# A change to a kernel

A Trainium2 kernel in raw Bass. Each change is traced through the code before it is run; then its result is given, and at the end why.

## The inputs

From the reference program:

~~~python
kernel_name = 'mk_gnn_resnorm_d1_gnn_r32_cc2a6d'
~~~

The reference program's inputs, by name, type and shape:

~~~text
x: float32 [3125, 32]
src: int32 [100000]
dst: int32 [100000]
edge_attr_3: float32 [100000, 3]
L0_gnn_stn1_w: float32 [125, 1, 64]
L0_gnn_stn1_b: float32 [64]
L0_gnn_stn2_w: float32 [125, 64, 64]
L0_gnn_stn2_b: float32 [64]
L0_gnn_stn3_w: float32 [64, 64]
L0_gnn_stn3_b: float32 [64]
L0_gnn_stn4_w: float32 [64, 3]
L0_gnn_stn4_b: float32 [3]
L0_gnn_conv_w: float32 [125, 32, 32]
L0_gnn_conv_b: float32 [32]
~~~

## The kernel

This version passes the check below. Parts that the changes do not touch are left out, as marked.

~~~python
import concourse.bass as bass
from concourse import mybir
from contextlib import ExitStack
F32 = mybir.dt.float32
BF16 = mybir.dt.bfloat16
I32 = mybir.dt.int32
ALU = mybir.AluOpType
ACT = mybir.ActivationFunctionType
AX = mybir.AxisListType
P = 128
N, FIN, FH = 3125, 32, 64
E, D = 100000, 3
KS = 5
K = KS ** D
NT = -(-N // P)
EP, ET = 125, E // 125
Q = 32
OV0 = NT * P
BT = 2 * NT
assert -(-E // Q) <= NT * P
TPB = P // (P // Q)
ST = BT * TPB
W = 8
A0, VALID, COL, ROW, CLO, CHI = 0, 3, 4, 5, 6, 7
HX = FH + FIN
BIG = 3.0e38
class Chain:
    def __init__(self, eng, sem):
        self.eng, self.sem, self.base, self.n = eng, sem, 0, 0
    def did(self, ins):
        ins.then_inc(self.sem, 1)
        self.n += 1
        return self.sem, self.base + self.n
    def need(self, ticket):
        self.eng.wait_ge(*ticket)
    def turn(self, start, it, per):
        self.base, self.n = start + it * per, 0
    def close(self, start, turns, per):
        assert self.n == per, (self.n, per)
        self.base, self.n = start + turns * per, 0
    def now(self):
        return self.base + self.n
def hold(eng, sem, value, held):
    eng.wait_ge(sem, value)
    eng.sem_inc(held, 1)
def spline_net(nc, x, src, dst, attr, w1, b1, w2, b2, w3, b3, w4, b4, wc, bc, out, dbg):
    with ExitStack() as ctx:
        def sb(name, shape, dt=F32, c=ctx):
            return c.enter_context(nc.sbuf_tensor(name, shape, dt))
        def ps(name, shape, dt=F32, c=ctx):
            return c.enter_context(nc.psum_tensor(name, shape, dt))
        def sem(name):
            return ctx.enter_context(nc.semaphore(name))
        slots = nc.dram_tensor("slots", (P * ST, W), F32, kind=dbg).ap()
        held = {e: sem(f"held_{e}") for e in ("pe", "act", "dve", "pool", "sp")}
        iota = sb("iota", [P, P])
        pid = sb("pid", [P, 1])
        npid = sb("npid", [P, 1])
# ... lines 59 to 73 stand in the diff
        ovn, ov_lo, ov_hi = sb("ovn", [P, NT]), sb("ov_lo", [P, NT]), sb("ov_hi", [P, NT])
        ovn_i, ov_i = sb("ovn_i", [P, NT], I32), sb("ov_i", [P, NT], I32)
        inv_degree = sb("inv_degree", [P, NT])
        of_block = sb("of_block", [P, P // Q])
        up_c, down_c, up_floor, down_floor = [sb(n, [P, D, KS]) for n in ("up_c", "down_c", "up_floor", "down_floor")]
        table = nc.dram_tensor("table", (NT * P, HX), F32, kind="Internal").ap()
        x_slots = nc.dram_tensor("x_slots", (P, ST * FIN), F32, kind="Internal").ap()
        t_nodes = nc.dram_tensor("t_nodes", (NT * P, D), F32, kind="Internal").ap()
# ... lines 82 to 99 stand in the diff
    SC = 40
    SN, CN = ET // SC, SC // C
# ... lines 102 to 116 left out
    before = sb("before", [P, ET + 1, NT], F32, ab)
# ... lines 118 to 121 left out
    hi_sum = sb("hi_sum", [P, NT], F32, ab)
    src_in, dst_in, attr_in, cleared = sem("src_in"), sem("dst_in"), sem("attr_in"), sem("cleared")
    zero_ready, const_ready, hot_ready, hist_ready = sem("zero_ready"), sem("const_ready"), sem("hot_ready"), sem("hist_ready")
    hist_free, dve_a, pool_a, over_ready, pre_ready = sem("hist_free"), sem("dve_a"), sem("pool_a"), sem("over_ready"), sem("pre_ready")
    with ExitStack() as pa:
# ... lines 127 to 155 left out
        def _(dve):
# ... lines 157 to 186 left out
            for h in range(NT):
                last = ch.did(nc.vector.tensor_tensor_scan(before[:, 1:ET + 1, h], onescan[:, :], before[:, 1:ET + 1, h],
# ... lines 189 to 198 left out
            nc.vector.tensor_copy(over[:, :], over_i[:, :]).then_inc(over_ready, 1)
            dve.wait_ge(pre_ready, 1)
# ... lines 201 to 206 stand in the diff
                                                      in1=over_ps[:, 0:NT], op0=ALU.add, op1=ALU.add))
            ch.need(t)
        @block.tensor
        def _(pe):
            pe.sem_inc(hist_ready, 2)
            with pe.Fori(0, GN // 2) as it:
                for u in range(2):
# ... lines 214 to 216 left out
                    for j in range(G):
                        last = nc.tensor.matmul(hist[:, u, j * NT:(j + 1) * NT], hot_lo[:, u, j], hot_hi[:, u, j],
# ... lines 219 to 239 left out
    away = sb("away", [P, C, P], F32, ab)
    junk = sb("junk", [EP, C, P], F32, ab)
    hi_mask = sb("hi_mask", [EP, C, NT], F32, ab)
    masked = sb("masked", [EP, C, 2, NT], F32, ab)
# ... lines 244 to 254 left out
    part = sb("part", [EP, 3, SC], F32, ab)
    cols_ready, bc_ready, hot_t_ready, found_ready, lookup_free = [sem(n) for n in (
        "cols_ready", "bc_ready", "hot_t_ready", "found_ready", "lookup_free")]
# ... lines 258 to 261 left out
        lo_bc = ps("lo_bc", [P, C, P], F32, pb)
# ... lines 263 to 400 left out
def hats(ch, at, shape, hat_consts, up, down, hat, valid):
    up_c, down_c, up_floor, down_floor = [c[:, :, :].unsqueeze(1).to_broadcast(shape) for c in hat_consts]
    wide = at.unsqueeze(3).to_broadcast(shape)
    v = ch.eng
    a = ch.did(v.tensor_tensor(up[:, :, :, :], wide, up_c, ALU.subtract))
    b = ch.did(v.tensor_tensor(down[:, :, :, :], down_c, wide, ALU.subtract))
    ch.need(a)
    ch.did(v.tensor_tensor(up[:, :, :, :], up[:, :, :, :], up_floor, ALU.max))
    ch.need(b)
    b = ch.did(v.tensor_tensor(down[:, :, :, :], down[:, :, :, :], down_floor, ALU.max))
    ch.need(b)
    a = ch.did(v.tensor_tensor(hat[:, :, :, :], up[:, :, :, :], down[:, :, :, :], ALU.min))
    ch.need(a)
    return ch.did(v.tensor_tensor(hat[:, :, 0, :], hat[:, :, 0, :], valid.unsqueeze(2).to_broadcast([P, TPB, KS]), ALU.mult))
HATS = 6
def first_layer(nc, sb, ps, sem, held, g):
    rec, slots, blocks = g["rec"], g["slots"], g["blocks"]
    PIECES = 5
    with ExitStack() as c:
        up, down = sb("up1", [P, TPB, D, KS], F32, c), sb("down1", [P, TPB, D, KS], F32, c)
        hat = sb("hat1", [P, TPB, D, KS], F32, c)
        hat01 = sb("hat01_1", [P, 2, TPB, KS * KS], F32, c)
        hat2 = sb("hat2_1", [P, 2, TPB, P // Q, KS], F32, c)
        sums = sb("sums", [KS * KS, P // Q, TPB, KS], F32, c)
        sum_ps = ps("sum_ps", [P, 2, 512], F32, c)
        row_ps = ps("row_ps", [P, 512], F32, c)
# ... lines 427 to 432 stand in the diff
            s = slots.rearrange("(p t) c -> p t c", p=P)
            sp.dma_start(g["wt1"][:, :], g["w1"].rearrange("(a b) i f -> a (b i f)", b=KS)).then_inc(w_in, 16)
            step = ST // PIECES
            for i in range(PIECES):
                sp.dma_start(rec[:, i * step:(i + 1) * step, :], s[:, i * step:(i + 1) * step, :]).then_inc(rec_in, 16)
            for q in range(P // Q):
# ... lines 439 to 446 stand in the diff
            for to, of, n in (("bt1", "b1", FH), ("bt2", "b2", FH), ("btc", "bc", FIN), ("bt4", "b4", D)):
                sp.dma_start(g[to][:, :], g[of].unsqueeze(0).to_broadcast([P, n])).then_inc(small_in, 16)
            sp.wait_ge(const_done, 1)
# ... lines 450 to 459 stand in the diff
            ch.did(nc.vector.reciprocal(g["inv_degree"][:, :], g["inv_degree"][:, :]))
            nc.vector.memset(g["of_block"][:, :], 0.0)
# ... lines 462 to 467 left out
            for q in range(P // Q):
                t = ch.did(nc.vector.memset(g["of_block"][q * Q:(q + 1) * Q, q:q + 1], 1.0))
# ... lines 470 to 476 stand in the diff
                    e = bass.ds(c * TPB, TPB)
                    t = hats(ch, rec[:, e, A0:A0 + D], [P, TPB, D, KS], g["hat_consts"], up, down, hat, rec[:, e, VALID])
                    dve.wait_ge(sum_ready, c + 1)
# ... lines 480 to 482 left out
                    ch.need(t)
                    nc.vector.tensor_tensor(hat01[:, u].rearrange("p t (a b) -> p t a b", a=KS),
# ... lines 485 to 492 stand in the diff
            ch.need(t)
            t = ch.did(nc.vector.tensor_copy(g["ov_lo"][:, :], g["ov_i"][:, :]))
# ... lines 495 to 497 left out
            ch.did(nc.vector.tensor_copy(g["ov_hi"][:, :], g["ov_i"][:, :]))
        @block.tensor
# ... lines 500 to 506 stand in the diff
                    for j in range(TPB):
                        h, jj = divmod(j, TPB // 2)
# ... lines 509 to 530 stand in the diff
        spread = sb("ov_spread_" + name, [P, 2, NT, F], F32, c)
        node = sb("node_" + name, [P, NT, F], F32, c)
        pos = sb("node_pos_" + name, [P, NT, F], F32, c)
        neg = sb("node_neg_" + name, [P, NT, F], F32, c)
        stat = sb("stat_" + name, [P, 3, NT], F32, c)
        eps = sb("eps_" + name, [P, 1], F32, c)
        add_ps = ps("add_ps_" + name, [P, 4 * 512], F32, c)
        s_spread, s_added, s_dve, s_neg, s_exp, s_out = [sem(n + name) for n in (
            "spread_ready_", "added_", "dve_g_", "neg_ready_", "exp_ready_", "out_stored_")]
        per_bank = 512 // F
        final = []
        banks = [(h, min(h + per_bank, NT)) for h in range(0, NT, per_bank)]
        block = c.enter_context(nc.Block())
        @block.vector
        def _(dve):
            ch = Chain(nc.vector, s_dve)
            nc.vector.memset(eps[:, :], 1e-5)
            ch.did(nc.vector.tensor_tensor(hot[:, :, :], iota[:, :].unsqueeze(1).to_broadcast([P, NT, P]),
                                           ov_lo[:, :].unsqueeze(2).to_broadcast([P, NT, P]), ALU.is_equal))
# ... lines 550 to 560 stand in the diff
            ch.need(t)
            t = ch.did(nc.vector.tensor_tensor(node[:, :, :], node[:, :, :], inv_degree[:, :].unsqueeze(2).to_broadcast([P, NT, F]), ALU.mult))
            ch.need(t)
# ... lines 564 to 585 left out
            nc.vector.tensor_scalar(stat[:, 1, :], stat[:, 1, :], 1.0 / F, 1e-5, ALU.mult, ALU.add).then_inc(s_neg, 1)
            dve.wait_ge(s_exp, 1)
            t = ch.did(nc.vector.reciprocal(stat[:, 2, :], stat[:, 2, :]))
            ch.need(t)
            ch.did(nc.vector.tensor_tensor(neg[:, :, :], node[:, :, :], stat[:, 2, :].unsqueeze(2).to_broadcast([P, NT, F]), ALU.mult))
# ... lines 591 to 603 stand in the diff
            if out is None:
                nc.scalar.activation(neg[:, :, :], neg[:, :, :], ACT.Exp).then_inc(s_exp, 1)
            else:
                nc.scalar.activation(stat[:, 2, :], stat[:, 1, :], ACT.Sqrt).then_inc(s_exp, 1)
        if out is not None:
            @block.sync
            def _(sp):
                sp.wait_ge(s_dve, final[0])
                full = N // P
# ... lines 613 to 618 stand in the diff
    with nc.Block() as block:
        @block.sync
        def _(sp):
# ... lines 622 to 729 stand in the diff
                            pool.indirect_dma_start(feat[:, u, j, :], None, table,
# ... lines 731 to 755 stand in the diff
            hid_t = sb("hid_t", [FH, NT * P], F32, c)
            pos, neg, act3 = [sb(n, [FH, NT * P], F32, c) for n in ("t_pos", "t_neg", "act3")]
# ... lines 758 to 760 left out
            s_tr, s_trc, s_w3, s_neg, s_exp, s_act3, s_w4, s_dve, s_tsb, s_st, s_st2, s_ov = [sem("t_" + n) for n in (
# ... lines 762 to 812 left out
            def _(pool):
                pool.wait_ge(s_st, 16)
                for o in range(NT):
                    pool.indirect_dma_start(t_sb[:, NT + o, :], None, t_nodes,
                                            bass.IndirectOffsetOnAxis(ap=ovn_i[:, o:o + 1], axis=0)).then_inc(s_ov, 16)
# ... lines 818 to 835 stand in the diff
                def _(sp):
                    for q in range(P // Q):
                        sp.dma_start(t_quad[q:q + 1, :].rearrange("o (b j d) -> o b j d", b=BT, d=D),
                                     t_blocks[q * Q:(q + 1) * Q, :].rearrange("j (b d) -> b j d", d=D).unsqueeze(0)).then_inc(s_quad, 16)
                    sp.wait_ge(s_quad, 64)
                @block.gpsimd
                def _(pool):
# ... lines 843 to 845 left out
                    t = ch.did(nc.gpsimd.affine_select(out=expand[:, :], in_=expand[:, :], compare_op=ALU.is_ge, fill=0.0,
                                                       base=0, pattern=[[1, P]], channel_multiplier=-Q))
# ... lines 848 to 891 stand in the diff
                            ch.need(t)
                            nc.scalar.activation(hot[:, u], away[:, u], ACT.Relu, scale=-1.0, bias=one[:, :]).then_inc(hot_ready, 1)
                @block.vector
# ... lines 895 to 914 stand in the diff
                CW = 480
                block = pc.enter_context(nc.Block())
# ... lines 917 to 940 left out
def kernel(**inputs):
# ... lines 942 to 946 left out
    for name in _INS:
        a = np.ascontiguousarray(inputs[name])
        arrays[f"in_{name}"] = a
        args.append(nc.dram_tensor(f"in_{name}", a.shape, mybir.dt.from_np(a.dtype), kind="ExternalInput").ap())
    args.append(nc.dram_tensor("out", (N, FIN), F32, kind="ExternalOutput").ap())
# ... lines 952 to 954 left out
~~~

## The check

Each version is built for the chip and then run in the instruction-level simulator with its race detector on. The run must end, and the outputs must be finite and agree with the reference within bounds. A version can fail by a data race, a semaphore race, a deadlock, NaN or inf, wrong values, a read of memory that it has not written, or a refusal by the build. The simulator fills memory that was never written with NaN and refuses most reads of bytes that still belong to an earlier tile.

## Change 1, to the kernel above

~~~diff
--- before.py
+++ after.py
@@ -59,15 +59,14 @@
         one = sb("one", [P, 1])
         ident = sb("ident", [P, P])
         deg = sb("deg", [P, NT])
+        pairs = sb("pairs", [P, 1], I32)
         with ExitStack() as ab:
-            place_edges(nc, ab, sb, ps, sem, held, src, dst, attr, slots, iota, pid, npid, one, ident, deg)
+            place_edges(nc, ab, sb, ps, sem, held, src, dst, attr, slots, iota, pid, npid, one, ident, deg, pairs)
         rec = sb("rec", [P, ST, W])
         blocks = sb("blocks", [P, BT, FH])
         hid = sb("hid", [P, NT, FH])
         x_nodes = sb("x_nodes", [P, NT, FIN])
         wt1 = sb("wt1", [KS * KS, KS * FH])
-        wt2 = sb("wt2", [K, FH * FH])
-        wtc = sb("wtc", [K, FIN * FIN])
         wt3, wt4 = sb("wt3", [FH, FH]), sb("wt4", [FH, D])
         bt1, bt2, btc, bt4 = sb("bt1", [P, FH]), sb("bt2", [P, FH]), sb("btc", [P, FIN]), sb("bt4", [P, D])
         bt3 = sb("bt3", [FH, 1])
@@ -82,18 +81,18 @@
         t_blocks = nc.dram_tensor("t_blocks", (P, BT * D), F32, kind="Internal").ap()
         hat_consts = (up_c, down_c, up_floor, down_floor)
         first_layer(nc, sb, ps, sem, held, locals())
-        gather_overflow(nc, sb, ps, sem, held, iota, blocks, ov_lo, ov_hi, inv_degree, bt1, FH, hid, "one")
+        gather_overflow(nc, sb, ps, sem, held, iota, blocks, pairs, ov_lo, ov_hi, inv_degree, bt1, FH, hid, "one")
         to_table(nc, sem, hid, x_nodes, table)
-        conv(nc, sb, ps, sem, held, "two", FH, rec, None, hat_consts, blocks, wt2, table, x_slots)
-        gather_overflow(nc, sb, ps, sem, held, iota, blocks, ov_lo, ov_hi, inv_degree, bt2, FH, hid, "two")
+        conv(nc, sb, ps, sem, held, "two", FH, rec, None, hat_consts, of_block, ident, pairs, blocks, w2, table, x_slots)
+        gather_overflow(nc, sb, ps, sem, held, iota, blocks, pairs, ov_lo, ov_hi, inv_degree, bt2, FH, hid, "two")
         with ExitStack() as c3:
             moved = sb("moved", [P, ST, D], F32, c3)
             t_node(nc, sb, ps, sem, held, hid, wt3, bt3, wt4, bt4, ident, ovn_i, t_nodes, t_blocks,
-                   rec, moved, iota, npid, one)
-            conv(nc, sb, ps, sem, held, "three", FIN, rec, moved, hat_consts, blocks, wtc, None, x_slots)
-        gather_overflow(nc, sb, ps, sem, held, iota, blocks, ov_lo, ov_hi, inv_degree, btc, FIN, None, "three",
+                   rec, moved, iota, npid, one, pairs)
+            conv(nc, sb, ps, sem, held, "three", FIN, rec, moved, hat_consts, of_block, ident, pairs, blocks, wc, None, x_slots)
+        gather_overflow(nc, sb, ps, sem, held, iota, blocks, pairs, ov_lo, ov_hi, inv_degree, btc, FIN, None, "three",
                         x_nodes, out)
-def place_edges(nc, ab, sb, ps, sem, held, src, dst, attr, slots, iota, pid, npid, one, ident, deg):
+def place_edges(nc, ab, sb, ps, sem, held, src, dst, attr, slots, iota, pid, npid, one, ident, deg, pairs):
     G = 20
     GN = ET // G
     C = 8
@@ -201,6 +200,9 @@
             t = ch.did(nc.vector.tensor_tensor_scan(hi_sum[:, :], onescan[:, 0:NT], over_ps[:, NT:2 * NT],
                                                     0.0, ALU.mult, ALU.add))
             ch.need(t)
+            t = ch.did(nc.vector.tensor_scalar(pairs[:, :], hi_sum[:, NT - 1:NT], float(OV0 + 2 * P - 1), None, ALU.add))
+            ch.need(t)
+            ch.did(nc.vector.tensor_scalar(pairs[:, :], pairs[:, :], 8, None, ALU.arith_shift_right))
             t = ch.did(nc.vector.tensor_tensor(over_at[:, :], hi_sum[:, :], over_ps[:, NT:2 * NT], ALU.subtract))
             ch.need(t)
             t = ch.did(nc.vector.scalar_tensor_tensor(out=over_at[:, :], in0=over_at[:, :], scalar=float(OV0 - 1),
@@ -427,6 +429,7 @@
         rec_in, small_in, const_done, w_in = sem("rec_in"), sem("small_in"), sem("const_done"), sem("w_in")
         hats_ready, sum_ready, sums_copied, row_ready, dve_c = [sem(n) for n in (
             "hats_ready", "sum_ready", "sums_copied", "row_ready", "dve_c")]
+        dve_ov = sem("dve_ov")
         block = c.enter_context(nc.Block())
         @block.sync
         def _(sp):
@@ -439,8 +442,6 @@
                 sp.dma_start(g["ovn"][q * Q:(q + 1) * Q, :],
                              s[q * Q, ST // 2:ST, ROW].rearrange("(b j) -> j b", j=TPB),
                              allow_slow_non_contiguous=True).then_inc(small_in, 16)
-            sp.dma_start(g["wt2"][:, :], g["w2"].rearrange("k i o -> k (i o)")).then_inc(small_in, 16)
-            sp.dma_start(g["wtc"][:, :], g["wc"].rearrange("k i o -> k (i o)")).then_inc(small_in, 16)
             sp.dma_start(g["wt3"][:, :], g["w3"]).then_inc(small_in, 16)
             sp.dma_start(g["wt4"][:, :], g["w4"]).then_inc(small_in, 16)
             sp.dma_start(g["bt3"][:, :], g["b3"].unsqueeze(1)).then_inc(small_in, 16)
@@ -450,10 +451,11 @@
             full = N // P
             sp.dma_start(g["x_nodes"][:, 0:full, :], g["x"][0:full * P, :].rearrange("(t p) f -> p t f", p=P)).then_inc(small_in, 16)
             sp.dma_start(g["x_nodes"][0:N - full * P, full, :], g["x"][full * P:N, :]).then_inc(small_in, 16)
-            sp.wait_ge(small_in, 16 * 15)
+            sp.wait_ge(small_in, 16 * 13)
         @block.vector
         def _(dve):
             nc.vector.memset(g["x_nodes"][:, :, :], 0.0).then_inc(const_done, 1)
+            nc.vector.memset(blocks[:, :, :], 0.0).then_inc(const_done, 1)
             ch = Chain(nc.vector, dve_c)
             t = ch.did(nc.vector.tensor_scalar(g["inv_degree"][:, :], g["deg"][:, :], 1.0, None, ALU.max))
             ch.need(t)
@@ -470,7 +472,8 @@
             dve.wait_ge(rec_in, 16 * PIECES)
             ch.need(t)
             start, per = ch.n, 2 * HATS
-            with dve.Fori(0, BT // 2) as it:
+            used = used_pairs(dve, g["pairs"])
+            with dve.Fori(0, BT // 2) as it, dve.If(it < used):
                 ch.turn(start, it, per)
                 for u in range(2):
                     c = it * 2 + u
@@ -485,8 +488,8 @@
                                             hat[:, :, 0, :].unsqueeze(3).to_broadcast([P, TPB, KS, KS]),
                                             hat[:, :, 1, :].unsqueeze(2).to_broadcast([P, TPB, KS, KS]),
                                             ALU.mult).then_inc(hats_ready, 1)
-            ch.close(start, BT // 2, per)
-            dve.wait_ge(small_in, 16 * 15)
+            ch = Chain(nc.vector, dve_ov)
+            dve.wait_ge(small_in, 16 * 13)
             t = ch.did(nc.vector.tensor_copy(g["ovn_i"][:, :], g["ovn"][:, :]))
             ch.need(t)
             t = ch.did(nc.vector.tensor_scalar(g["ov_i"][:, :], g["ovn_i"][:, :], P - 1, None, ALU.bitwise_and))
@@ -500,7 +503,8 @@
         def _(pe):
             pe.sem_inc(sum_ready, 2)
             pe.wait_ge(w_in, 16)
-            with pe.Fori(0, BT // 2) as it:
+            used = used_pairs(pe, g["pairs"])
+            with pe.Fori(0, BT // 2) as it, pe.If(it < used):
                 for u in range(2):
                     c = it * 2 + u
                     hold(pe, hats_ready, c + 1, held["pe"])
@@ -509,22 +513,25 @@
                         last = nc.tensor.matmul(sum_ps[0:KS * KS, h, jj * 20:(jj + 1) * 20], hat01[:, u, j, :],
                                                 hat2[:, u, j].rearrange("p q k -> p (q k)"), start=True, stop=True)
                     last.then_inc(sum_ready, 1)
-                    hold(pe, sums_copied, c * 2 + 1, held["pe"])
+                    hold(pe, sums_copied, c * 3 + 2, held["pe"])
                     for k in range(KS):
                         last = nc.tensor.matmul(row_ps[:, 0:FH], sums[:, :, :, k].rearrange("p q t -> p (q t)"),
                                                 g["wt1"][:, k * FH:(k + 1) * FH], start=(k == 0), stop=(k == KS - 1))
                     last.then_inc(row_ready, 1)
         @block.scalar
         def _(act):
-            with act.Fori(0, BT) as c:
-                act.wait_ge(sum_ready, c + 3)
-                nc.scalar.copy(sums[:, :, 0:TPB // 2, :].rearrange("p q t k -> p t q k"),
-                               sum_ps[0:KS * KS, 0, 0:320].rearrange("p (t q k) -> p t q k", q=P // Q, k=KS))
-                nc.scalar.copy(sums[:, :, TPB // 2:TPB, :].rearrange("p q t k -> p t q k"),
-                               sum_ps[0:KS * KS, 1, 0:320].rearrange("p (t q k) -> p t q k", q=P // Q, k=KS)).then_inc(sums_copied, 1)
-                hold(act, row_ready, c + 1, held["act"])
-                nc.scalar.copy(blocks[:, bass.ds(c, 1), :].rearrange("p t f -> p (t f)"), row_ps[:, 0:FH]).then_inc(sums_copied, 1)
-def gather_overflow(nc, sb, ps, sem, held, iota, blocks, ov_lo, ov_hi, inv_degree, bias, F, hid, name, x_nodes=None, out=None):
+            act.wait_ge(const_done, 2)
+            used = used_pairs(act, g["pairs"])
+            with act.Fori(0, BT // 2) as it, act.If(it < used):
+                for u in range(2):
+                    c = it * 2 + u
+                    act.wait_ge(sum_ready, c + 3)
+                    for h in range(2):
+                        nc.scalar.copy(sums[:, :, h * (TPB // 2):(h + 1) * (TPB // 2), :].rearrange("p q t k -> p t q k"),
+                                       sum_ps[0:KS * KS, h, 0:320].rearrange("p (t q k) -> p t q k", q=P // Q, k=KS)).then_inc(sums_copied, 1)
+                    hold(act, row_ready, c + 1, held["act"])
+                    nc.scalar.copy(blocks[:, bass.ds(c, 1), :].rearrange("p t f -> p (t f)"), row_ps[:, 0:FH]).then_inc(sums_copied, 1)
+def gather_overflow(nc, sb, ps, sem, held, iota, blocks, pairs, ov_lo, ov_hi, inv_degree, bias, F, hid, name, x_nodes=None, out=None):
     with ExitStack() as c:
         hot = sb("ov_hot_" + name, [P, NT, P], F32, c)
         mask = sb("ov_mask_" + name, [P, NT, NT], F32, c)
@@ -550,11 +557,12 @@
             t = ch.did(nc.vector.tensor_tensor(mask[:, :, :], iota[:, 0:NT].unsqueeze(1).to_broadcast([P, NT, NT]),
                                                ov_hi[:, :].unsqueeze(2).to_broadcast([P, NT, NT]), ALU.is_equal))
             ch.need(t)
-            for o in range(NT):
-                if o >= 2:
-                    dve.wait_ge(s_added, o - 1)
-                nc.vector.tensor_tensor(spread[:, o % 2], blocks[:, NT + o, 0:F].unsqueeze(1).to_broadcast([P, NT, F]),
+            def spread_tile(i, o):
+                if i >= 2:
+                    dve.wait_ge(s_added, i - 1)
+                nc.vector.tensor_tensor(spread[:, i % 2], blocks[:, NT + o, 0:F].unsqueeze(1).to_broadcast([P, NT, F]),
                                         mask[:, o, :].unsqueeze(2).to_broadcast([P, NT, F]), ALU.mult).then_inc(s_spread, 1)
+            over_tiles(dve, pairs, spread_tile, s_spread)
             dve.wait_ge(s_added, NT)
             t = ch.did(nc.vector.tensor_tensor(node[:, :, :], blocks[:, 0:NT, 0:F],
                                                add_ps[:, 0:NT * F].rearrange("p (t f) -> p t f", f=F), ALU.add))
@@ -591,13 +599,14 @@
             final.append(ch.now())
         @block.tensor
         def _(pe):
-            for o in range(NT):
-                pe.wait_ge(s_spread, o + 1)
+            def add_tile(i, o):
+                pe.wait_ge(s_spread, i + 1)
                 for b0, b1 in banks:
                     last = nc.tensor.matmul(add_ps[:, b0 * F:b1 * F], hot[:, o, :],
-                                            spread[:, o % 2, b0:b1, :].rearrange("p t f -> p (t f)"),
-                                            start=(o == 0), stop=(o == NT - 1))
+                                            spread[:, i % 2, b0:b1, :].rearrange("p t f -> p (t f)"),
+                                            start=(i == 0), stop=(i == NT - 1))
                 last.then_inc(s_added, 1)
+            over_tiles(pe, pairs, add_tile, s_added)
         @block.scalar
         def _(act):
             act.wait_ge(s_neg, 1)
@@ -613,6 +622,17 @@
                 sp.dma_start(out[0:full * P, :].rearrange("(t p) f -> p t f", p=P), neg[:, 0:full, :]).then_inc(s_out, 16)
                 sp.dma_start(out[full * P:N, :], neg[0:N - full * P, full, :]).then_inc(s_out, 16)
                 sp.wait_ge(s_out, 32)
+def over_tiles(eng, pairs, step, done):
+    used = used_pairs(eng, pairs)
+    step(0, 0)
+    for o in range(2, NT, 3):
+        some = range(o, min(o + 3, NT))
+        with eng.If(NT + o < used * 2):
+            for each in some:
+                step(each - 1, each)
+        with eng.Else():
+            eng.sem_inc(done, len(some))
+    step(NT - 1, 1)
 def to_table(nc, sem, hid, x_nodes, table):
     stored = sem("table_stored")
     t = table.rearrange("(t p) f -> p t f", p=P)
@@ -622,108 +642,121 @@
             sp.dma_start(t[:, :, 0:FH], hid[:, :, :]).then_inc(stored, 16)
             sp.dma_start(t[:, :, FH:HX], x_nodes[:, :, :]).then_inc(stored, 16)
             sp.wait_ge(stored, 32)
-def conv(nc, sb, ps, sem, held, name, F, rec, moved, hat_consts, blocks, wt, table, x_slots):
-    TS = 512 // F
-    NS = TPB // TS
+def conv(nc, sb, ps, sem, held, name, F, rec, moved, hat_consts, of_block, ident, pairs, blocks, weights, table, x_slots):
+    NQ = P // Q
+    UT = 1024 // (NQ * F)
+    NU = TPB // UT
     with ExitStack() as c:
         up, down = sb("up" + name, [P, TPB, D, KS], F32, c), sb("down" + name, [P, TPB, D, KS], F32, c)
-        hat = sb("hat" + name, [P, TPB, D, KS], F32, c)
+        wt = sb("wt" + name, [K, F * F], F32, c)
         hat01 = sb("hat01" + name, [P, TPB, KS * KS], F32, c)
-        basis = sb("basis" + name, [P, 2, TS, K], F32, c)
+        basis = sb("basis" + name, [P, 2, UT, K], F32, c)
+        apart = sb("apart" + name, [P, 2, UT, NQ, F], F32, c)
         wide = HX if table is not None else F
         feat = sb("feat" + name, [P, 2, TPB, wide], F32, c)
-        agg = sb("agg" + name, [K, P // Q, TPB, F], F32, c)
-        agg_ps = ps("agg_ps" + name, [P, P // Q, 512], F32, c)
-        row_ps = ps("row_ps" + name, [P, 512], F32, c)
-        b_ready, sub_ready, act_copied, dve_copied, row_ready, s_dve = [sem(n + name) for n in (
-            "basis_ready_", "sub_ready_", "act_copied_", "dve_copied_", "row_ready_", "dve_h_")]
+        agg = sb("agg" + name, [K, 2 * TPB, NQ, F], F32, c)
+        rows_t = sb("rows_t" + name, [F, 2, NQ, TPB], F32, c)
+        agg_ps = ps("agg_ps" + name, [P, 2, 1024], F32, c)
+        rows_ps = ps("rows_ps" + name, [P, 512], F32, c)
+        turned_ps = ps("turned_ps" + name, [P, 512], F32, c)
+        unit_ready, unit_done, unit_copied, rows_ready, rows_copied, turned, weights_in, s_dve = [sem(n + name) for n in (
+            "unit_ready_", "unit_done_", "unit_copied_", "rows_ready_", "rows_copied_", "turned_", "weights_in_", "dve_h_")]
         came = [sem("came0_" + name), sem("came1_" + name)]
         if table is not None:
             index = sb("index", [P, 2, TPB], I32, c)
-            x_part = sb("x_part", [P, 2, TPB, FIN], F32, c)
+            x_part = sb("x_part", [P, TPB, FIN], F32, c)
             x_ready, x_free, x_stored, index_ready = [sem(n) for n in ("x_ready", "x_free", "x_stored", "index_ready")]
         block = c.enter_context(nc.Block())
         @block.vector
         def _(dve):
             ch = Chain(nc.vector, s_dve)
-            dve.sem_inc(dve_copied, 1)
+            dve.sem_inc(unit_ready, 2 * NU)
+            used = used_pairs(dve, pairs)
             per = 2 * (HATS + 1)
-            def sub_basis(c, s):
-                g = c * NS + s
-                dve.wait_ge(sub_ready, g + 1)
-                nc.vector.tensor_tensor(basis[:, s % 2].rearrange("p t (a b) -> p t a b", b=KS),
-                                        hat01[:, s * TS:(s + 1) * TS, :].unsqueeze(3).to_broadcast([P, TS, KS * KS, KS]),
-                                        hat[:, s * TS:(s + 1) * TS, 2, :].unsqueeze(2).to_broadcast([P, TS, KS * KS, KS]),
-                                        ALU.mult).then_inc(b_ready, 1)
-            with dve.Fori(0, BT // 2) as it:
+            with dve.Fori(0, BT // 2) as it, dve.If(it < used):
                 ch.turn(0, it, per)
                 for u in range(2):
                     c = it * 2 + u
                     e = bass.ds(c * TPB, TPB)
                     at = rec[:, e, A0:A0 + D] if moved is None else moved[:, e, :]
-                    t = hats(ch, at, [P, TPB, D, KS], hat_consts, up, down, hat, rec[:, e, VALID])
+                    t = hats(ch, at, [P, TPB, D, KS], hat_consts, up, down, up, rec[:, e, VALID])
+                    hat = up
                     ch.need(t)
                     t = ch.did(nc.vector.tensor_tensor(hat01[:, :, :].rearrange("p t (a b) -> p t a b", a=KS),
                                                        hat[:, :, 0, :].unsqueeze(3).to_broadcast([P, TPB, KS, KS]),
                                                        hat[:, :, 1, :].unsqueeze(2).to_broadcast([P, TPB, KS, KS]),
                                                        ALU.mult))
                     ch.need(t)
-                    sub_basis(c, 0)
-                    for s in range(NS):
-                        if s + 1 < NS:
-                            sub_basis(c, s + 1)
-                        dve.wait_ge(sub_ready, c * NS + s + 3)
-                        nc.vector.tensor_copy(agg[:, 2:4, s * TS:(s + 1) * TS, :].rearrange("p q t f -> p q (t f)"),
-                                              agg_ps[:K, 2:4, :]).then_inc(dve_copied, 1)
+                    dve.wait_ge(came[u], (it + 1) * (16 * (TPB if table is not None else 1)))
+                    for i in range(NU):
+                        ts = slice(i * UT, (i + 1) * UT)
+                        dve.wait_ge(unit_done, c * NU + i + 1)
+                        nc.vector.tensor_tensor(basis[:, i % 2].rearrange("p t (a b) -> p t a b", b=KS),
+                                                hat01[:, ts, :].unsqueeze(3).to_broadcast([P, UT, KS * KS, KS]),
+                                                hat[:, ts, 2, :].unsqueeze(2).to_broadcast([P, UT, KS * KS, KS]),
+                                                ALU.mult)
+                        nc.vector.tensor_tensor(apart[:, i % 2], feat[:, u, ts, 0:F].unsqueeze(2).to_broadcast([P, UT, NQ, F]),
+                                                of_block[:, :].unsqueeze(1).unsqueeze(3).to_broadcast([P, UT, NQ, F]),
+                                                ALU.mult).then_inc(unit_ready, 1)
             ch.close(0, BT // 2, per)
         @block.scalar
         def _(act):
-            act.sem_inc(act_copied, 1)
-            with act.Fori(0, BT // 2) as it:
+            act.dma_start(wt[:, :], weights.rearrange("k i o -> k (i o)")).then_inc(weights_in, 16)
+            act.sem_inc(unit_copied, 2)
+            if table is not None:
+                act.sem_inc(x_ready, 2)
+            used = used_pairs(act, pairs)
+            with act.Fori(0, BT // 2) as it, act.If(it < used):
                 for u in range(2):
                     c = it * 2 + u
                     if table is not None:
                         act.wait_ge(came[u], (it + 1) * (16 * TPB))
                         hold(act, x_free, c + 1, held["act"])
-                        nc.scalar.copy(x_part[:, u], feat[:, u, :, FH:HX]).then_inc(x_ready, 1)
-                    for s in range(NS):
-                        act.wait_ge(sub_ready, c * NS + s + 3)
-                        nc.scalar.copy(agg[:, 0:2, s * TS:(s + 1) * TS, :].rearrange("p q t f -> p q (t f)"),
-                                       agg_ps[:K, 0:2, :]).then_inc(act_copied, 1)
-                    hold(act, row_ready, c + 3, held["act"])
-                    nc.scalar.copy(blocks[:, bass.ds(c, 1), 0:F].rearrange("p t f -> p (t f)"), row_ps[:, 0:F])
+                        nc.scalar.copy(x_part[:, :, :], feat[:, u, :, FH:HX]).then_inc(x_ready, 1)
+                    for i in range(NU):
+                        act.wait_ge(unit_done, c * NU + i + 3)
+                        nc.scalar.copy(agg[:, u * TPB + i * UT:u * TPB + (i + 1) * UT].rearrange("p t q f -> p (t q f)"),
+                                       agg_ps[:K, i % 2, :]).then_inc(unit_copied, 1)
+                act.wait_ge(rows_ready, it + 1)
+                nc.scalar.copy(rows_t[:, :, :, :].rearrange("p u q t -> p u t q"),
+                               rows_ps[:F, 0:2 * P].rearrange("p (u t q) -> p u t q", u=2, q=NQ)).then_inc(rows_copied, 1)
+                hold(act, turned, it + 1, held["act"])
+                nc.scalar.copy(blocks[:, bass.ds(it * 2, 2), 0:F], turned_ps[:, 0:2 * F].rearrange("p (t f) -> p t f", t=2))
         @block.tensor
         def _(pe):
-            pe.sem_inc(sub_ready, 2)
-            pe.sem_inc(row_ready, 2)
-            with pe.Fori(0, BT // 2) as it:
-                for u in range(2):
-                    c = it * 2 + u
-                    hold(pe, came[u], (it + 1) * (16 * (TPB if table is not None else 1)), held["pe"])
-                    for s in range(NS):
-                        g = c * NS + s
-                        hold(pe, b_ready, g + 1, held["pe"])
-                        hold(pe, act_copied, g + 1, held["pe"])
-                        hold(pe, dve_copied, g + 1, held["pe"])
-                        for j in range(TS):
-                            for q in range(P // Q):
-                                last = nc.tensor.matmul(agg_ps[:K, q, j * F:(j + 1) * F], basis[q * Q:(q + 1) * Q, s % 2, j, :],
-                                                        feat[q * Q:(q + 1) * Q, u, s * TS + j, 0:F], start=True, stop=True)
-                        last.then_inc(sub_ready, 1)
-                    hold(pe, act_copied, c * NS + NS + 1, held["pe"])
-                    hold(pe, dve_copied, c * NS + NS + 1, held["pe"])
-                    rows = agg[:, :, :, :].rearrange("p q t f -> p (q t) f")
-                    for f in range(F):
-                        last = nc.tensor.matmul(row_ps[:, 0:F], rows[:, :, f], wt[:, f * F:(f + 1) * F],
-                                                start=(f == 0), stop=(f == F - 1))
-                    last.then_inc(row_ready, 1)
+            pe.sem_inc(unit_done, 2)
+            pe.wait_ge(weights_in, 16)
+            used = used_pairs(pe, pairs)
+            with pe.Fori(0, BT // 2) as it, pe.If(it < used):
+                for u in range(2):
+                    for i in range(NU):
+                        g = (it * 2 + u) * NU + i
+                        hold(pe, unit_ready, g + 2 * NU + 1, held["pe"])
+                        hold(pe, unit_copied, g + 1, held["pe"])
+                        for j in range(UT):
+                            last = nc.tensor.matmul(agg_ps[:K, i % 2, j * NQ * F:(j + 1) * NQ * F], basis[:, i % 2, j, :],
+                                                    apart[:, i % 2, j].rearrange("p q f -> p (q f)"), start=True, stop=True)
+                        last.then_inc(unit_done, 1)
+                hold(pe, unit_copied, it * (2 * NU) + 2 * NU + 2, held["pe"])
+                flat = agg[:, :, :, :].rearrange("p t q f -> p (t q) f")
+                for f in range(F):
+                    last = nc.tensor.matmul(rows_ps[:F, 0:2 * P], wt[:, f * F:(f + 1) * F], flat[:, :, f],
+                                            start=(f == 0), stop=(f == F - 1))
+                last.then_inc(rows_ready, 1)
+                hold(pe, rows_copied, it + 1, held["pe"])
+                for u in range(2):
+                    last = nc.tensor.transpose(turned_ps[:, u * F:(u + 1) * F], rows_t[:, u].rearrange("p q t -> p (q t)"),
+                                               ident[:F, :F])
+                last.then_inc(turned, 1)
         if table is not None:
             @block.gpsimd
             def _(pool):
-                with pool.Fori(0, BT // 2) as it:
+                used = used_pairs(pool, pairs)
+                with pool.Fori(0, BT // 2) as it, pool.If(it < used):
                     for u in range(2):
                         c = it * 2 + u
-                        hold(pool, row_ready, c + 1, held["pool"])
+                        hold(pool, unit_ready, c * NU + NU, held["pool"])
+                        hold(pool, x_ready, c + 1, held["pool"])
                         nc.gpsimd.tensor_copy(index[:, u, :], rec[:, bass.ds(c * TPB, TPB), COL]).then_inc(index_ready, 1)
                         hold(pool, index_ready, c + 1, held["pool"])
                         for j in range(TPB):
@@ -731,25 +764,29 @@
                                                     bass.IndirectOffsetOnAxis(ap=index[:, u, j:j + 1], axis=0)).then_inc(came[u], 16)
             @block.sync
             def _(sp):
-                sp.sem_inc(x_free, 2)
-                with sp.Fori(0, BT // 2) as it:
+                sp.sem_inc(x_free, 1)
+                used = used_pairs(sp, pairs)
+                with sp.Fori(0, BT // 2) as it, sp.If(it < used):
                     for u in range(2):
                         c = it * 2 + u
-                        hold(sp, x_ready, c + 1, held["sp"])
+                        hold(sp, x_ready, c + 3, held["sp"])
                         sp.dma_start(x_slots[:, bass.ds(c * (TPB * FIN), TPB * FIN)],
-                                     x_part[:, u].rearrange("p t f -> p (t f)")).then_inc(x_stored, 16)
+                                     x_part[:, :, :].rearrange("p t f -> p (t f)")).then_inc(x_stored, 16)
                         hold(sp, x_stored, c * 16 + 16, held["sp"])
                         sp.sem_inc(x_free, 1)
         else:
             @block.sync
             def _(sp):
-                with sp.Fori(0, BT // 2) as it:
+                used = used_pairs(sp, pairs)
+                with sp.Fori(0, BT // 2) as it, sp.If(it < used):
                     for u in range(2):
                         c = it * 2 + u
-                        hold(sp, row_ready, c + 1, held["sp"])
+                        hold(sp, unit_ready, c * NU + NU, held["sp"])
                         sp.dma_start(feat[:, u].rearrange("p t f -> p (t f)"),
                                      x_slots[:, bass.ds(c * (TPB * FIN), TPB * FIN)]).then_inc(came[u], 16)
-def t_node(nc, sb, ps, sem, held, hid, wt3, bt3, wt4, bt4, ident, ovn_i, t_nodes, t_blocks, rec, moved, iota, npid, one):
+def used_pairs(eng, pairs):
+    return eng.value_load(pairs[0:1, 0:1], min_val=1, max_val=BT // 2)
+def t_node(nc, sb, ps, sem, held, hid, wt3, bt3, wt4, bt4, ident, ovn_i, t_nodes, t_blocks, rec, moved, iota, npid, one, pairs):
     with ExitStack() as cc:
         t_sb = sb("t_sb", [P, BT, D], F32, cc)
         with ExitStack() as c:
@@ -818,18 +855,21 @@
                 pool.wait_ge(s_ov, 16 * NT)
         with ExitStack() as c:
             C = 8
-            G = ST // C
+            G = 2 * TPB // C
             t_quad = sb("t_quad", [P // Q, ST * D], F32, c)
             expand = sb("expand", [P // Q, P], F32, c)
-            low = sb("low", [P, 2, C], F32, c)
+            ident_b = sb("ident_b", [P, P], BF16, c)
+            t_part = sb("t_part", [P, 3, NT * D], BF16, c)
+            t_rest = sb("t_rest", [P, 2, NT * D], F32, c)
+            low = sb("low", [P, 2, C], BF16, c)
             hi_mask = sb("hi_mask3", [P, 2, C, NT], F32, c)
-            away = sb("away3", [P, 2, C, P], F32, c)
-            hot = sb("hot3", [P, 2, C, P], F32, c)
-            masked = sb("masked3", [P, C, NT, D], F32, c)
-            low_ready, bc_ready, hot_ready, got_ready, masked_ready, s_act, s_dve, s_pool, s_quad, s_exp, s_red = [sem("e_" + n) for n in (
-                "low_ready", "bc_ready", "hot_ready", "got_ready", "masked_ready", "act", "dve", "pool", "quad_in", "expanded", "reduced")]
+            away = sb("away3", [P, 2, C, P], BF16, c)
+            hot = sb("hot3", [P, 2, C, P], BF16, c)
+            masked = sb("masked3", [P, 2, C, NT, D], F32, c)
+            low_ready, bc_ready, hot_ready, got_ready, masked_ready, s_act, s_dve, s_pool, s_quad, s_red, s_part = [sem("e_" + n) for n in (
+                "low_ready", "bc_ready", "hot_ready", "got_ready", "masked_ready", "act", "dve", "pool", "quad_in", "reduced", "part")]
             with ExitStack() as pc:
-                lo_bc = ps("lo_bc3", [P, 2, C, P], F32, pc)
+                lo_bc = ps("lo_bc3", [P, 2, C, P], BF16, pc)
                 got = ps("got", [P, 2, C, P], F32, pc)
                 block = pc.enter_context(nc.Block())
                 @block.sync
@@ -848,44 +888,46 @@
                     ch.need(t)
                     ch.did(nc.gpsimd.affine_select(out=expand[:, :], in_=expand[:, :], compare_op=ALU.is_ge, fill=0.0,
                                                    base=Q - 1, pattern=[[-1, P]], channel_multiplier=Q))
-                    with pool.Fori(0, G // 2) as it:
-                        for u in range(2):
-                            g = it * 2 + u
+                    used = used_pairs(pool, pairs)
+                    with pool.Fori(0, BT // 2) as it, pool.If(it < used):
+                        for i in range(G):
+                            g = it * G + i
                             hold(pool, bc_ready, g + 1, held["pool"])
-                            nc.gpsimd.tensor_copy(low[:, u, :], rec[:, bass.ds(g * C, C), CLO]).then_inc(low_ready, 1)
+                            nc.gpsimd.tensor_copy(low[:, i % 2, :], rec[:, bass.ds(g * C, C), CLO]).then_inc(low_ready, 1)
                 @block.tensor
                 def _(pe):
                     pe.sem_inc(bc_ready, 2)
+                    pe.wait_ge(s_part, 5)
                     def turn_low(g, u):
                         hold(pe, low_ready, g + 1, held["pe"])
                         hold(pe, hot_ready, g + 1, held["pe"])
                         for j in range(C):
-                            last = nc.tensor.transpose(lo_bc[:, u, j, :], low[:, u, j:j + 1].to_broadcast([P, P]), ident[:, :])
+                            last = nc.tensor.transpose(lo_bc[:, u, j, :], low[:, u, j:j + 1].to_broadcast([P, P]), ident_b[:, :])
                         last.then_inc(bc_ready, 1)
                     def fetch(g, u):
                         hold(pe, hot_ready, g + 3, held["pe"])
                         hold(pe, masked_ready, g + 1, held["pe"])
                         for j in range(C):
-                            last = nc.tensor.matmul(got[:, u, j, 0:NT * D], hot[:, u, j, :],
-                                                    t_sb[:, 0:NT, :].rearrange("p t d -> p (t d)"), start=True, stop=True)
+                            for part in range(3):
+                                last = nc.tensor.matmul(got[:, u, j, 0:NT * D], hot[:, u, j, :], t_part[:, part, :],
+                                                        start=(part == 0), stop=(part == 2))
                         last.then_inc(got_ready, 1)
-                    turn_low(0, 0)
-                    with pe.Fori(0, G // 2 - 1) as it:
-                        turn_low(it * 2 + 1, 1)
-                        fetch(it * 2, 0)
-                        turn_low(it * 2 + 2, 0)
-                        fetch(it * 2 + 1, 1)
-                    turn_low(G - 1, 1)
-                    fetch(G - 2, 0)
-                    fetch(G - 1, 1)
+                    used = used_pairs(pe, pairs)
+                    with pe.Fori(0, BT // 2) as it, pe.If(it < used):
+                        turn_low(it * G, 0)
+                        for i in range(G):
+                            if i + 1 < G:
+                                turn_low(it * G + i + 1, (i + 1) % 2)
+                            fetch(it * G + i, i % 2)
                 @block.scalar
                 def _(act):
                     act.sem_inc(hot_ready, 2)
                     ch = Chain(nc.scalar, s_act)
-                    with act.Fori(0, G // 2) as it:
-                        ch.turn(0, it, 2)
-                        for u in range(2):
-                            g = it * 2 + u
+                    used = used_pairs(act, pairs)
+                    with act.Fori(0, BT // 2) as it, act.If(it < used):
+                        ch.turn(0, it, G)
+                        for i in range(G):
+                            g, u = it * G + i, i % 2
                             act.wait_ge(bc_ready, g + 3)
                             t = ch.did(nc.scalar.activation(away[:, u], lo_bc[:, u], ACT.Abs, bias=npid[:, :]))
                             act.wait_ge(got_ready, g + 1)
@@ -895,20 +937,35 @@
                 def _(dve):
                     dve.sem_inc(masked_ready, 2)
                     dve.sem_inc(got_ready, 2)
+                    ch = Chain(nc.vector, s_part)
+                    t_flat = t_sb[:, 0:NT, :].rearrange("p t d -> p (t d)")
+                    t = ch.did(nc.vector.tensor_copy(t_part[:, 0, :], t_flat))
+                    ch.need(t)
+                    t = ch.did(nc.vector.tensor_tensor(t_rest[:, 0, :], t_flat, t_part[:, 0, :], ALU.subtract))
+                    ch.need(t)
+                    t = ch.did(nc.vector.tensor_copy(t_part[:, 1, :], t_rest[:, 0, :]))
+                    ch.need(t)
+                    nc.vector.memset(moved[:, :, :], 0.0)
+                    nc.vector.tensor_copy(ident_b[:, :], ident[:, :])
+                    t = ch.did(nc.vector.tensor_tensor(t_rest[:, 1, :], t_rest[:, 0, :], t_part[:, 1, :], ALU.subtract))
+                    ch.need(t)
+                    t = ch.did(nc.vector.tensor_copy(t_part[:, 2, :], t_rest[:, 1, :]))
+                    ch.need(t)
                     ch = Chain(nc.vector, s_dve)
-                    with dve.Fori(0, G // 2) as it:
-                        ch.turn(0, it, 2)
-                        for u in range(2):
-                            g = it * 2 + u
+                    used = used_pairs(dve, pairs)
+                    with dve.Fori(0, BT // 2) as it, dve.If(it < used):
+                        ch.turn(0, it, G)
+                        for i in range(G):
+                            g, u = it * G + i, i % 2
                             t = ch.did(nc.vector.tensor_tensor(hi_mask[:, u], iota[:, 0:NT].unsqueeze(1).to_broadcast([P, C, NT]),
                                                                rec[:, bass.ds(g * C, C), CHI].unsqueeze(2).to_broadcast([P, C, NT]),
                                                                ALU.is_equal))
                             ch.need(t)
                             dve.wait_ge(got_ready, g + 3)
-                            nc.vector.tensor_tensor(masked[:, :, :, :], got[:, u, :, 0:NT * D].rearrange("p c (h d) -> p c h d", d=D),
+                            nc.vector.tensor_tensor(masked[:, u], got[:, u, :, 0:NT * D].rearrange("p c (h d) -> p c h d", d=D),
                                                     hi_mask[:, u].unsqueeze(3).to_broadcast([P, C, NT, D]), ALU.mult).then_inc(masked_ready, 1)
                             dve.wait_ge(masked_ready, g + 3)
-                            nc.vector.tensor_reduce(moved[:, bass.ds(g * C, C), :], masked[:, :, :, :].rearrange("p c h d -> p c d h"), AX.X, ALU.add).then_inc(s_red, 1)
+                            nc.vector.tensor_reduce(moved[:, bass.ds(g * C, C), :], masked[:, u].rearrange("p c h d -> p c d h"), AX.X, ALU.add)
             with ExitStack() as pc:
                 row_t = ps("row_t", [P, 8, 512], F32, pc)
                 s_row, s_new, s_ch = sem("row_t_ready"), sem("new_ready"), sem("dve_n")
~~~

### Trace

1. The hunks, in order (NT = 25, BT = 50, TPB = 32, OV0 = 3200).
- Top level: new `pairs` [P,1] int32; `wt2`, `wtc` removed; calls re-plumbed.
- `place_edges`: two VectorE instructions write `pairs` from `hi_sum`.
- `first_layer`: new `dve_ov`; two loads removed, `small_in` 15 → 13; `blocks` memset on `const_done`; loops gated by `it < used`; `sums_copied` three per block.
- `gather_overflow`: loops replaced by `over_tiles` (`s_spread`, `s_added`, `spread`, `add_ps`).
- `conv`: rewritten (`wt`, `apart`, doubled `agg`, `rows_t`, `agg_ps`, `rows_ps`, `turned_ps`, new semaphores, `hat` aliased to `up`).
- `t_node`: bf16 `low`, `lo_bc`, `hot`, `t_part`; gated loops; `moved` zeroed.

2. `pairs`. It is `(total + 3200 + 255) >> 8`, with `total` the last column of the scan `hi_sum`. For total = 0 this is 13, so blocks 0..25 are covered; for total = 3125 it is 25, inside `max_val`. The shift follows `ch.need(t)` on the add. `used_pairs` first reads it in `first_layer`, a later block. The values stay below 2^24, so the add is exact.

3. `first_layer` counts. `small_in`: 4 (`ovn`) + 3 (`wt3`, `wt4`, `bt3`) + 4 biases + 2 `x_nodes` = 13, matching both waits; the waits dropped exactly the two removed loads. `sums_copied` for block c reaches 3c+1, 3c+2 (halves), 3c+3 (`blocks` copy). TensorE holds at `c * 3 + 2`: 2, 5, and 149 at c = 49, so both halves of `sums` are in and the previous `row_ps` read (3c) is done. ScalarE waits `const_done >= 2` before writing `blocks`, after the memset. Skipped blocks stay zero. The fresh chain on `dve_ov` avoids tickets that skipped trips never pay.

4. `over_tiles`, indices. `step(0, 0)`; groups o = 2, 5, …, 23 give i = 1..23; `step(24, 1)` closes. Totals are 25 on each semaphore whichever branch runs, so `pe.wait_ge(s_spread, 25)` and `dve.wait_ge(s_added, NT)` need every increment, and no wait hangs. `start` is on i = 0, always executed.

5. Is the `Else` branch taken? Group o = 23 runs only if 48 < 2·used, so used = 25, total ≥ 2945. With 100000 edges over 3125 nodes the mean degree equals Q = 32; the lines forming the overflow count are left out, but a total near 1400 gives used = 18. Then `NT + o < 36` holds for o = 2, 5, 8, and o = 11..23 take `Else`. Any used below 25 skips at least one group.

6. `s_spread` at the boundary, used = 18. The last real step is i = 9: VectorE waits `s_added >= 8`, issues the `tensor_tensor` into `spread[:, 1]` with `.then_inc(s_spread, 1)`, and `s_spread` stands at 9 until it completes. The next VectorE-queue work is the branch and `eng.sem_inc(done, len(some))`, +3, with no wait between. TensorE sits at `pe.wait_ge(s_spread, i + 1)` = 10. Is the +3 ordered behind the completion of step 9? The Trainium skill's page "PSUM — Partial Sum Buffer" states that a sequencer-only instruction waits only for earlier instructions to be dispatched, not completed, so a bare increment is no completion signal. The counter can go 9 → 12 while 25·64 elements per partition of `spread[:, 1]` are still being written. The wait for 10 can be met either by the attached increment or by the bare one, and in the second case the matmuls of i = 9 read `spread[:, 1]` mid-write. No printed line closes this.

7. `s_added`, same boundary. TensorE issues the matmuls of i = 9, then bare increments 3+3+3+3+2 = 14. VectorE's `step(24, 1)` waits `s_added >= 23` to overwrite `spread[:, 0]`, last read by i = 8. The value 23 is reached with 9 matmul increments (i = 0..8, which complete in program order) plus all 14, or with 10 plus a bare increment that crosses it. The buffer is safe either way.

8. `conv` space. Persistent tensors: 1140 (`iota` … `pairs`) + 51200 + 12800 + 6400 + 3200 + 1280 + 268 + 656 + 600 + 256 = 77800 bytes. Layer "two": 3840 + 16384 + 3200 + 4000 + 8192 + 24576 + 65536 + 1024 + 256 + 4096 = 131104. The sum is 208904, roughly 4,000 below the about 208 KiB that "SBUF — State Buffer" in the Trainium skill gives as usable. PSUM takes 4 + 1 + 1 banks. Each unit matmul writes 256 (or 128) columns inside one bank.

9. `conv` semaphores, F = 64 (UT = 4, NU = 8). `unit_ready` starts at 16. TensorE holds `g + 17` (unit g written) and `unit_copied >= g + 1` with preset 2 (copy of g−2 done, freeing `agg_ps[:, i % 2]`). VectorE waits `unit_done >= g + 1` with preset 2 before reusing `basis`/`apart`. GpSimd at c = 2 needs `unit_ready >= 24` (all `apart` reads of block 0) and `x_ready >= 3` (ScalarE's read of `feat[:, 0]`). The row matmuls wait `16·it + 18`, all 16 copies. `agg` is rewritten after ScalarE's `rows_ready` wait. `x_free` preset 1 matches the single `x_part`. These counts balance.

10. `hat = up`. The last `basis` instruction of block c reads `up[:, ts, 2, :]` with no increment; after `apart`, the next `hats` overwrites `up` without a wait. This is a same-engine write after a read with one instruction between; the Trainium skill does not say whether that needs a semaphore. It stays a possible fault, and lies after `gather_overflow` "one".

11. `t_node`. `CLO` indexes a partition below 128, exact in bf16; a bf16 transpose writes its input dtype, matching `lo_bc3`, 2 KiB per slot. `pe.wait_ge(s_part, 5)` is the fifth chained instruction, issued after the `ident_b` copy, which has no increment of its own. Three bf16 parts accumulate in fp32 with `start` on part 0. G = 8 is even, so slot parity carries across trips. `masked[:, u]` is rewritten two steps of `g` later, behind `ch.need(t)`.

12. Weighing. `place_edges` and `first_layer` trace clean. The first open fault is in `gather_overflow` "one": `pe.wait_ge(s_spread, 10)` can be met by two unordered increments, structurally, once any group is skipped. The unordered read of `spread` is its consequence, and step 10 comes later. The forecast is a semaphore race, with a data-race report as the alternative.

Verdict before the run: it fails with a semaphore race (chance of passing: 27 in 100).

### Result

The version failed with a semaphore race.

~~~text
SemaphoreRace: DVE (I-1593) increments semaphore 140:spread_ready_one from 10 to 13 and is not ordered after PE (I-1717)'s wait for it >= 9, which can be met by DVE (I-1578) (incremented it to 9) and also by this update: on hardware the wait may pass after either.
~~~

## Trying a fix

Step 6 found it. In `over_tiles`, DVE's bare 10 to 13 on `spread_ready_one` is the `Else` of o = 11; the message names PE's wait for 9 (i = 8). Here the branch first waits for `done >= o - 1`.

~~~diff
--- before.py
+++ after.py
@@ -632,4 +632,5 @@
                 step(each - 1, each)
         with eng.Else():
+            eng.wait_ge(done, o - 1)
             eng.sem_inc(done, len(some))
     step(NT - 1, 1)
~~~

Before group o, steps 0 to o - 2 have added o - 1, so the new wait counts exactly the engine's own earlier completions: 10 at o = 11, then 13, 16, 19, 22. Every bare increment then follows all that the other engine's waits counted. No deadlock arises, since each engine waits only for its own issued work. The risk is a fault hidden behind this one, chiefly the overwrite of `up` in `conv` from step 10. Chance of passing: 77 in 100.

The patched version failed with a data race.

~~~text
RaceCondition: Single-core race (core 0)
WRITE(uptwo) without proper synchronization with prior op READ(uptwo) which is DVE instruction #2034, but this WRITE is only synchronized with DVE instructions through #2033.
Prior Instruction I-1984 : DVE TensorTensor wait:S[unit_done_two]>=R[DVE_tmp_1981] out=[dt.float32@basistwo_set:[[1000, 128], [1, 500]]] in=[dt.float32@hat01two_set+600:[[800, 128], [1, 100], [0, 5]], dt.float32@uptwo_set+370:[[480, 128], [15, 4], [0, 25], [1, 5]]] op=AluOpType.mult 
Current Instruction I-1991 : DVE TensorTensor out=[dt.float32@uptwo_set:[[480, 128], [1, 480]]] in=[dt.float32@rec_set:R[DVE_tmp_2000][[12800, 128], [8, 32], [1, 3], [0, 5]], dt.float32@up_c_set:[[15, 128], [0, 32], [1, 15]]] op=AluOpType.subtract  update:S[dve_h_two]++1
~~~

### A second try, on top of the first

The first fault is gone: the run is past `gather_overflow` "one", and a fault it hid now shows in `conv` "two". Step 10 left it open. I-1984, DVE #2034, is a `basis` product reading `up`; offset 370 is t = 24 + 2/3, that is 24 · 15 + 10, so hat component 2 of t = 24, unit 6 at UT = 4. I-1991 is the first subtract of the next `hats`, overwriting all 480 elements of `up`, while DVE is ordered only through #2033. Passing `up` as `hat` set it off: the old first write touched no array that `basis` read. Units 6 and 7 may both be unfinished, since waits on `unit_done` reach only older units. The repair must await block c - 1's last `apart` product, which follows every `basis` read: `unit_ready` at 2 * NU preset plus c * NU.

~~~diff
--- before.py
+++ after.py
@@ -681,4 +681,5 @@
                     e = bass.ds(c * TPB, TPB)
                     at = rec[:, e, A0:A0 + D] if moved is None else moved[:, e, :]
+                    dve.wait_ge(unit_ready, c * NU + 2 * NU)
                     t = hats(ch, at, [P, TPB, D, KS], hat_consts, up, down, up, rec[:, e, VALID])
                     hat = up
~~~

At c = 0 the wait is for 16, the preset; at c = 1 it is for 24, reached when unit 7's `apart` product completes, behind all eight reads of `up`. Only VectorE raises `unit_ready`, in its own order, so neither a deadlock nor a second source arises. Both `conv` layers share the line. In `first_layer` the separate `hat` is rewritten only after a later ticket. What remains is a fault hidden further on, in `t_node` or in values. Chance of passing: 80 in 100.

The patched version passed the check.

The run confirms both waits together: the check passes, though nothing was run on a chip. The `Else` wait also changes `s_added`, which no run tested alone. Both waits order real completions. For the second fault only the checker's report is shown: VectorE takes its instructions in order, and no run shows that a chip would overwrite `up` before the earlier product has read it. Try 2's "must await block c - 1's last `apart` product" is too strong: the last `basis` product is enough.

## Why change 1 failed

The first rule stands behind the message: an increment that a wait did not count and that could also meet it must be ordered after that wait or after the increments that the wait counted. The bare increment was ordered after neither. Step 6 gives the chip side: a sequencer-only increment waits for dispatch, not completion. A chip can be harmed, since matmuls may read a half-written `spread` slot (not run). The original loop had only attached increments.

The second rule comes from the second message: the checker wants a write ordered after the completion of an earlier read of the same bytes, also on one engine. Before the change `hats` wrote a separate `hat`, and only behind `ch.need(b)`, a ticket taken after the last `basis` read.

The trace in hindsight. Step 6 decided the first fault, one wait too late. "`s_spread` stands at 9 until it completes" and "TensorE sits at … = 10" are not assured: `s_added >= 8` covers steps 0..7 only, so the counter may be 8 and TensorE at the wait for 9. Step 12's first open fault is thus the wait for 9, not 10.

Step 5 guessed used = 18 from left-out lines; the jump from 10 fits 17 or 18. Step 10's unordered rewrite of `up` was a fault in its own right, as the second run showed.

To carry over. When a branch skips producer steps and tops up their semaphore with a bare `sem_inc`, list every consumer wait that the bare increment is not ordered after. For each of those that does not count the bare increment and could be met by it, the bare increment must be ordered after the increments that the wait counted, as the `Else` wait makes it; otherwise the wait can pass before the real producer completes. When a change aliases two arrays, look for every reader that the new first write must wait for.
